# A change to a kernel

A Trainium2 kernel in raw Bass. Each change is traced through the code before it is run; then its result is given, and at the end why.

## The inputs

The reference program's inputs, by name, type and shape:

~~~text
x: float32 [4, 512, 256]
ctx_1024: float32 [4, 1601, 256]
mask_BxSxS2_ik1: int32 [4, 512, 1601]
g_xattn: float32 [1]
g_ffn: float32 [1]
L0_xattn_Wq: float32 [256, 256]
L0_xattn_bq: float32 [256]
L0_xattn_Wk: float32 [256, 256]
L0_xattn_bk: float32 [256]
L0_xattn_Wv: float32 [256, 256]
L0_xattn_bv: float32 [256]
L0_xattn_Wo: float32 [256, 256]
L0_xattn_bo: float32 [256]
L0_ffn_w1: float32 [1024, 256]
L0_ffn_b1: float32 [1024]
L0_ffn_w2: float32 [256, 1024]
L0_ffn_b2: float32 [256]
~~~

## The kernel

This version passes the check below. Parts that the changes do not touch are left out, as marked.

~~~python
from contextlib import ExitStack
import concourse.bass as bass
from concourse import mybir
ALU = mybir.AluOpType
ACT = mybir.ActivationFunctionType
AX_X = mybir.AxisListType.X
F32 = mybir.dt.float32
BF16 = mybir.dt.bfloat16
I32 = mybir.dt.int32
P = 128
B, S, D = 4, 512, 256
SK = 1601
H, DH = 16, 16
F = 1024
DC = D // P
QT = S // P
FC = F // P
KT = -(-SK // P)
KLAST = SK - (KT - 1) * P
HG = 4
NG = H // HG
GR = HG * DH
PARTS = 3
# ... lines 24 to 30 left out
KEY_BLOCKS = [(k, min(512, SK - k)) for k in range(0, SK, 512)]
# ... lines 32 to 35 left out
    return KLAST if kt == KT - 1 else P
def layernorm_scales(nc, v, mean_var, rstd, var_ready, std_ready, step, base, index):
    nc.vector.tensor_scalar(rstd[:, :, 0], mean_var[:, :, 1], LN_EPS, None, ALU.add).then_inc(var_ready, 1)
# ... lines 39 to 45 stand in the diff
            return es.enter_context(nc.sbuf_tensor(name, shape, dt))
        def sem(name):
            return es.enter_context(nc.semaphore(name))
        wq_s, wk_s, wv_s = sb("wq_s", [P, DC, D]), sb("wk_s", [P, DC, D]), sb("wv_s", [P, DC, D])
        bq_s, bk_s, bv_s = sb("bq_s", [P, DC]), sb("bk_s", [P, DC]), sb("bv_s", [P, D])
        x_s, xn, xT = sb("x_s", [P, QT, D]), sb("xn", [P, QT, D]), sb("xT", [P, DC, S])
        stats, mean_var, rstd = sb("stats", [P, QT, 6]), sb("mean_var", [P, QT, 2]), sb("rstd", [P, QT, 2])
        c_s, cT = sb("c_s", [P, KT, D]), sb("cT", [P, DC, SK])
        kp, krest = sb("kp", [P, PARTS, DC, SK], BF16), sb("krest", [P, DC, SK])
# ... lines 55 to 63 stand in the diff
        fill = sb("fill", [DH, SK + S], BF16)
        ps = es.enter_context(nc.psum_tensor("ps1", [P, 8, 512], F32))
        psb = ps[:, :, :].bitcast(BF16)
# ... lines 67 to 73 stand in the diff
        hi_ready, rest_ready, mid_ready, lo_ready = sem("hi_ready"), sem("rest_ready"), sem("mid_ready"), sem("lo_ready")
        bias_ready, wait_carrier = sem("bias_ready"), sem("wait_carrier1")
# ... lines 76 to 89 stand in the diff
        NJ, NA, NV, NS = len(jobs), len(jobs_act), len(jobs_dve), len(splits)
        ROW_STEPS = 6
        def job_done(b, job):
            return b * NJ + jobs.index(job) + 1
# ... lines 94 to 99 left out
        def operand(kind, m, kb):
            if kind == "q":
                return qp, qrest, bq_s, m, 0, S
            return kp, krest, bk_s, m, KEY_BLOCKS[kb][0], KEY_BLOCKS[kb][1]
# ... lines 104 to 111 stand in the diff
                    sp.dma_start(dst[:, :], src.rearrange("(c p) -> p c", p=P), allow_slow_non_contiguous=True).then_inc(weights_in, 16)
                sp.dma_start(bv_s[:, :], bv.rearrange("(a d) -> a d", a=1).to_broadcast([P, D])).then_inc(weights_in, 16)
                sp.wait_ge(consts_ready, 6)
                for h in range(HG):
                    sp.dma_start(ones_d[:, h, :], fill[:, 0:SK]).then_inc(fill_out, 16)
                    sp.dma_start(zeros_d[:, h, :], fill[:, SK:SK + S]).then_inc(fill_out, 16)
                def load_rows(b):
                    sp.wait_ge(xn_ready, b * QT)
                    sp.dma_start(x_s[:, :, :], x[b, :, :].rearrange("(t p) d -> p t d", p=P)).then_inc(x_in, 16)
                    if not first(b):
                        sp.wait_ge(filled, b * NJ - NJ + jobs.index(("cT", DC - 1, len(KEY_BLOCKS) - 1)) + 1)
                    sp.dma_start(c_s[:, 0:KT - 1, :], ctx_in[b, 0:(KT - 1) * P, :].rearrange("(t p) d -> p t d", p=P)).then_inc(c_in, 16)
                    sp.dma_start(c_s[0:KLAST, KT - 1, :], ctx_in[b, (KT - 1) * P:SK, :]).then_inc(c_in, 16)
# ... lines 125 to 144 stand in the diff
                load_rows(0)
                load_rows(1)
                store(0)
# ... lines 148 to 154 stand in the diff
                sp.wait_ge(v_out, B * NG * 16)
                sp.wait_ge(bias_out, B * 16)
                sp.wait_ge(biasT_out, B * 16)
            @block.gpsimd
            def _(pool):
                nc.gpsimd.memset(w["ident"][:, :], 0.0).then_inc(ident_step, 1)
# ... lines 161 to 171 left out
                def batch(b):
# ... lines 173 to 178 left out
                    for n, (kind, m, kb) in enumerate(splits):
                        parts, rest, _, m, c0, cn = operand(kind, m, kb)
                        pool.wait_ge(mid_ready, b * NS + n + 1)
                        nc.gpsimd.tensor_tensor(parts[:, 2, m, c0:c0 + cn], rest[:, m, c0:c0 + cn],
                                                parts[:, 1, m, c0:c0 + cn], ALU.subtract).then_inc(lo_ready, 1)
                        if n in (1, 3):
                            load_mask(2 + n // 2)
                batch(0)
                with nc.gpsimd.Fori(1, B) as b:
# ... lines 188 to 206 stand in the diff
                    n_split = 0
                    def round_mid(n):
                        kind, m, kb = splits[n]
                        parts, rest, _, m, c0, cn = operand(kind, m, kb)
                        act.wait_ge(rest_ready, b * NS + n + 1)
                        nc.scalar.activation(parts[:, 1, m, c0:c0 + cn], rest[:, m, c0:c0 + cn], ACT.Copy).then_inc(mid_ready, 1)
                    for n, (kind, i, kb) in enumerate(jobs):
# ... lines 214 to 236 left out
                        else:
                            parts, rest, bias_s, m, c0, cn = operand(kind, i, kb)
# ... lines 239 to 241 left out
                            nc.scalar.activation(parts[:, 0, m, c0:c0 + cn], ps[:, bank, 0:cn], ACT.Identity,
                                                 bias=bias_s[:, m:m + 1]).then_inc(hi_ready, 1)
# ... lines 244 to 246 left out
                            if n_split == NS:
                                round_mid(NS - 1)
# ... lines 249 to 268 stand in the diff
                    v.wait_ge(x_in, 16 * b + 16)
                    for t in range(QT):
# ... lines 271 to 277 left out
                    if not first(b):
                        v.wait_ge(filled, b * NJ - NJ + jobs.index(("xT", DC - 1, 0)) + 1)
                    for t in range(QT):
                        nc.vector.tensor_scalar(xn[:, t, :], x_s[:, t, :], mean_var[:, t, 0:1], rstd[:, t, 1:2],
                                                ALU.subtract, ALU.mult).then_inc(xn_ready, 1)
                    v.wait_ge(bias_out, 16 * b)
                    converted = 0
# ... lines 285 to 290 stand in the diff
                            nc.vector.scalar_tensor_tensor(rest[:, m, c0:c0 + cn], ps[:, bank, 0:cn], bias_s[:, m:m + 1],
                                                           parts[:, 0, m, c0:c0 + cn], ALU.add, ALU.subtract).then_inc(rest_ready, 1)
                            v.wait_ge(rest_ready, b * NS + n_split + 1)
                            v.sem_inc(dve_freed, 1)
# ... lines 295 to 300 left out
                        elif kind == "v":
# ... lines 302 to 305 left out
                            for t in range(tiles):
                                last = nc.vector.tensor_tensor(
                                    vals[0:r, i + t, :, 0:DH],
                                    ps[0:r, bank, t * D:(t + 1) * D].rearrange("p (h c) -> p h c", h=H),
# ... lines 310 to 315 stand in the diff
                    nc.vector.scalar_tensor_tensor(maskodd[:, :], masksum[:, :], -float(S), masksum[:, :],
                                                   ALU.add, ALU.mult).then_inc(row_step, 1)
                    v.wait_ge(row_step, step + 1)
                    nc.vector.tensor_reduce(same[:, 0:1], maskodd[:, :], AX_X, ALU.min).then_inc(row_step, 1)
                    v.wait_ge(row_step, step + 2)
                    nc.vector.tensor_scalar(w["mixed"][:, bass.ds(b, 1)], same[:, 0:1], 0.0, None, ALU.is_lt).then_inc(row_step, 1)
                    nc.vector.tensor_scalar(same[:, 1:2], same[:, 0:1], 0.0, MASKED, ALU.is_ge, ALU.mult).then_inc(row_step, 1)
                    v.wait_ge(row_step, step + 4)
                    nc.vector.tensor_scalar(maskrow[:, :], masksum[:, :], float(S), None, ALU.is_equal).then_inc(row_step, 1)
                    v.wait_ge(row_step, step + 5)
                    nc.vector.tensor_scalar(maskrow[:, :], maskrow[:, :], same[:, 1:2], None, ALU.mult).then_inc(row_step, 1)
# ... lines 327 to 347 stand in the diff
                        bank = n % 8
                        before, earlier = bank_before(n)
                        if not (earlier and first(b)):
                            if before in jobs_act:
                                pe.wait_ge(act_freed, b * NA + (jobs_act.index(before) + 1 - NA * earlier))
                            else:
                                pe.wait_ge(dve_freed, b * NV + (jobs_dve.index(before) + 1 - NV * earlier))
                        if kind == "cT":
# ... lines 356 to 362 stand in the diff
                                last = nc.tensor.transpose(ps[:, bank, q:q + r], c_s[0:r, (k0 + q) // P, i * P:(i + 1) * P],
                                                           w["ident"][0:r, 0:r])
                        elif kind == "xT":
                            pe.wait_ge(xn_ready, b * QT + QT)
                            for q in range(QT):
                                last = nc.tensor.transpose(ps[:, bank, q * P:(q + 1) * P], xn[:, q, i * P:(i + 1) * P], w["ident"][:, :])
                        elif kind == "q":
                            pe.wait_ge(act_freed, b * NA + jobs_act.index(("xT", DC - 1, 0)) + 1)
                            for c in range(DC):
                                last = nc.tensor.matmul(ps[:, bank, :], wq_s[:, c, i * P:(i + 1) * P], xT[:, c, :],
                                                        start=c == 0, stop=c == DC - 1)
                        elif kind == "k":
                            k0, kn = KEY_BLOCKS[kb]
                            for c in range(DC):
                                last = nc.tensor.matmul(ps[:, bank, 0:kn], wk_s[:, c, i * P:(i + 1) * P], cT[:, c, k0:k0 + kn],
                                                        start=c == 0, stop=c == DC - 1)
                        elif kind == "v":
                            for t in range(2 if i < KT - 1 else 1):
                                r = keys_in(i + t)
                                for c in range(DC):
                                    last = nc.tensor.matmul(ps[0:r, bank, t * D:(t + 1) * D], cT[:, c, (i + t) * P:(i + t) * P + r],
# ... lines 384 to 389 left out
                        else:
                            pe.wait_ge(bias_ready, b * QT + QT)
                            for t in range(2 if i < KT - 1 else 1):
                                r = keys_in(i + t)
                                for q in range(QT):
                                    last = nc.tensor.transpose(psb[0:r, bank, t * S + q * P:t * S + (q + 1) * P],
                                                               bias[:, q, (i + t) * P:(i + t) * P + r], w["ident16"][:, :])
                        last.then_inc(filled, 1)
# ... lines 398 to 403 stand in the diff
def order(next1, next2):
    chunks = [("C1", m) for m in range(EARLY, MC)] * next1 + [("C2", m) for m in range(EARLY)] * next2
# ... lines 406 to 425 left out
def units(steps):
    return [x for x in steps if x[0] in "ST"]
# ... lines 428 to 434 stand in the diff
            return es.enter_context(nc.sbuf_tensor(name, shape, dt))
        def sem(name):
            return es.enter_context(nc.semaphore(name))
        kst = [sb(f"kst{g}", [P, HG, SK], BF16) for g in range(NG)]
        qst = [sb(f"qst{g}", [P, HG, S], BF16) for g in range(NG)]
        vst = [sb(f"vst{g}", [P, KT, HG * 2 * DH]) for g in range(NG)]
        bias, biasT = sb("bias2", [P, QT, SK], BF16), sb("biasT2", [P, KT, S], BF16)
# ... lines 442 to 448 left out
        wo_s, bo_s, gate, b1_s, b2_s = w["wo"], w["bo"], w["gate"], w["b1"], w["b2"]
# ... lines 450 to 456 left out
        wo_zeroed, consts_in, gates_ready, biases_gated = sem("wo_zeroed"), sem("consts_in"), sem("gates_ready"), sem("biases_gated")
# ... lines 458 to 466 left out
        STEPS = 6
# ... lines 468 to 475 left out
        def load_stack(sp, g, gi, b):
            def rows(t, r0, r1):
# ... lines 478 to 491 left out
        with nc.Block() as block:
            @block.sync
            def _(sp):
                for g in range(NG):
                    for r0, filled_in in ((MAX_ROW, rows_in), (MASK_ROW, mask_rows_in)):
                        sp.dma_start(kst[g][r0:r0 + DH, :, :], ones_d[:, :, :]).then_inc(filled_in, 16)
                    sp.dma_start(qst[g][MASK_ROW:MASK_ROW + DH, :, :], zeros_d[:, :, :]).then_inc(mask_rows_in, 16)
                    sp.dma_start(qst[g][MAX_ROW + PARTS:P, :, :], zeros_d[1:1 + P - MAX_ROW - PARTS, :, :]).then_inc(rows_in, 16)
                    sp.wait_ge(mask_rows_in, (g + 1) * 32)
                    load_stack(sp, g, g, 0)
                sp.wait_ge(wo_zeroed, 1)
                for g in range(NG):
# ... lines 504 to 510 stand in the diff
                    sp.dma_start(gate[:, k:k + 1], src.rearrange("(a d) -> a d", a=1).to_broadcast([P, 1])).then_inc(consts_in, 16)
                max_rows_in(sp, 0, 1)
# ... lines 513 to 531 left out
            def _(pool):
                for qt in range(QT):
                    pool.dma_start(bias[:, qt, :], bias_d[0, :, qt, :]).then_inc(bias_in[qt], 16)
                pool.dma_start(biasT[:, :, :], biasT_d[0, :, :, :]).then_inc(biasT_in, 16)
                nc.gpsimd.memset(wo_s[:, :, :], 0.0).then_inc(wo_zeroed, 1)
# ... lines 537 to 542 stand in the diff
                    pool.dma_start(sums_d[b, g * HG:(g + 1) * HG, :], outs[DH::2 * DH, g % 2, :]).then_inc(out_stored[g % 2], 16)
                def next_bias(b, qt):
                    pool.wait_ge(max_taken, (b * NG + NG - 1) * MC + (qt + 1) * HG * NCH)
                    pool.dma_start(bias[:, qt, :], bias_d[b + 1, :, qt, :]).then_inc(bias_in[qt], 16)
# ... lines 547 to 566 left out
            def _(act):
                def copy_maxima(b_unit, n):
# ... lines 569 to 575 stand in the diff
                    for g in range(NG):
                        for step in units(group_steps(last, g)):
                            if step[0] == "T":
                                act.wait_ge(max_in, (b * NG + g + 1) * PARTS * 16)
# ... lines 580 to 594 left out
            def _(v):
# ... lines 596 to 604 left out
                def split_max(g, gi):
                    base = gi * STEPS
# ... lines 607 to 679 left out
                        last = nc.tensor.matmul(ps_s[0:r, n % RING, :], w["ident16"][0:r, 0:r], biasT[0:r, kt, :],
                                                start=False, stop=True)
# ... lines 682 to 729 left out
def finish(nc, w, x, heads_d, sums_d, recips_d, out):
    with ExitStack() as es:
        def sb(name, shape, dt=F32):
            return es.enter_context(nc.sbuf_tensor(name, shape, dt))
        def sem(name):
            return es.enter_context(nc.semaphore(name))
        wo_s, bo_s, gate, b1_s, b2_s = w["wo"], w["bo"], w["gate"], w["b1"], w["b2"]
        sums, recips = sb("sums3", [P, H * S // P]), sb("recips3", [P, H * S // P])
        heads, recip = sb("heads", [P, 2, NG, S]), sb("recip", [P, 2, NG, S])
# ... lines 739 to 745 stand in the diff
        ps_h = es.enter_context(nc.psum_tensor("ps_h", [P, 4, S], F32))
        init = sem("init3")
        sums_in, recips_ready, recips_out = sem("sums_in3"), sem("recips_ready"), sem("recips_out3")
# ... lines 749 to 756 stand in the diff
            def _(sp):
                def load_batch(b):
# ... lines 759 to 761 left out
                    sp.dma_start(heads[:, b % 2, :, :], heads_d[b * NG:(b + 1) * NG, :, :].rearrange("g p c -> p g c")).then_inc(heads_in[b % 2], 16)
                    for h in range(HG):
                        src = recips_d[b, :, :].rearrange("(a g h) s -> a h g s", a=1, h=HG)[:, h, :, :].to_broadcast([DH, NG, S])
# ... lines 765 to 771 stand in the diff
                sp.dma_start(recips_d[B - 1, :, :].rearrange("h s -> (h s)").rearrange("(p c) -> p c", p=P), recips[:, :]).then_inc(recips_out, 16)
                load_batch(2)
                sp.wait_ge(recips_out, 16)
# ... lines 775 to 781 stand in the diff
                        nc.gpsimd.tensor_tensor(heads[:, b % 2, g, :], heads[:, b % 2, g, :], recip[:, b % 2, g, :], ALU.mult).then_inc(scaled, 1)
                def add_biases(b):
                    pool.wait_ge(x_in[b % 2], 16 * (b // 2) + 16)
                    for t in range(QT):
                        last = nc.gpsimd.tensor_tensor(xb[:, b, t, :], x_s[:, b % 2, t, :], bo_s[:, :], ALU.add)
# ... lines 787 to 792 left out
                for b in range(B):
                    pool.wait_ge(x1_ready, (b + 1) * QT)
                    for t in range(QT):
# ... lines 796 to 803 stand in the diff
            def _(act):
                for b in range(B):
# ... lines 806 to 825 stand in the diff
                        v.wait_ge(x1_ready, b * QT + t + 1)
                        nc.vector.bn_stats(stats[:, t, :], x1[:, b, t, :]).then_inc(ln_step, 1)
                    v.wait_ge(ln_step, base + QT)
                    for t in range(QT):
                        nc.vector.bn_aggr(mean_var[:, t, :], stats[:, t, :]).then_inc(ln_step, 1)
                    v.wait_ge(ln_step, base + 2 * QT)
                    layernorm_scales(nc, v, mean_var, rstd, var_ready, std_ready, ln_step, base + 2 * QT + 1, b)
# ... lines 833 to 864 stand in the diff
                    pe.wait_ge(xn_ready, (b + 1) * QT)
                    if b:
                        pe.wait_ge(xT_ready, b * DC)
                    for c in range(DC):
                        for t in range(QT):
                            last = nc.tensor.transpose(ps_t[:, c, t * P:(t + 1) * P], xn[:, b, t, c * P:(c + 1) * P], w["ident"][:, :])
                        last.then_inc(transposed, 1)
                def widen(b):
                    pe.wait_ge(xT_ready, (b + 1) * DC)
# ... lines 874 to 893 stand in the diff
                    if b + 1 < B:
                        transposes(b + 1)
# ... lines 896 to 899 left out
def gated_cross_attention_block(nc, x, ctx_in, mask, g_attn, g_ffn, wq, bq, wk, bk, wv, bv, wo, bo, w1, b1, w2, b2, out):
    def dram(name, shape, dt=F32):
        return nc.dram_tensor(name, shape, dt, kind="Internal").ap()
    kparts_d = dram("kparts_d", (B * NG, PARTS, DH, HG, SK), BF16)
    qparts_d = dram("qparts_d", (B * NG, PARTS, DH, HG, S), BF16)
    values_d = dram("values_d", (B * NG, P, KT, HG * 2 * DH))
# ... lines 906 to 911 stand in the diff
    with ExitStack() as es:
        w = {
            "ident": es.enter_context(nc.sbuf_tensor("ident", [P, P], F32)),
            "ident16": es.enter_context(nc.sbuf_tensor("ident16", [P, P], BF16)),
            "wo": es.enter_context(nc.sbuf_tensor("wo_s", [P, NG, D], F32)),
            "bo": es.enter_context(nc.sbuf_tensor("bo_s", [P, D], F32)),
# ... lines 918 to 930 stand in the diff
        "L0_xattn_Wv", "L0_xattn_bv", "L0_xattn_Wo", "L0_xattn_bo", "L0_ffn_w1", "L0_ffn_b1", "L0_ffn_w2", "L0_ffn_b2"]
def kernel(**inputs):
# ... lines 933 to 946 left out
~~~

## The check

Each version is built for the chip and then run in the instruction-level simulator with its race detector on. The run must end, and the outputs must be finite and agree with the reference within bounds. A version can fail by a data race, a semaphore race, a deadlock, NaN or inf, wrong values, a read of memory that it has not written, or a refusal by the build. The simulator fills memory that was never written with NaN and refuses most reads of bytes that still belong to an earlier tile.

## Change 1, to the kernel above

~~~diff
--- before.py
+++ after.py
@@ -39,7 +39,7 @@
     v.wait_ge(std_ready, index + 1)
     nc.vector.reciprocal(rstd[:, :, 1], rstd[:, :, 0]).then_inc(step, 1)
     v.wait_ge(step, base)
-def prepare(nc, w, x, ctx_in, mask, wq, bq, wk, bk, wv, bv, w1, w2, kparts_d, qparts_d, values_d, bias_d, biasT_d,
+def prepare(nc, w, x, ctx_in, mask, wq, bq, wk, bk, wv, bv, w1, w2, alpha2_d, kparts_d, qparts_d, values_d, bias_d, biasT_d,
             maskrow_d, ones_d, zeros_d):
     with ExitStack() as es:
         def sb(name, shape, dt=F32):
@@ -55,9 +55,11 @@
         qp, qrest = sb("qp", [P, PARTS, DC, S], BF16), sb("qrest", [P, DC, S])
         vals = sb("vals", [P, KT, H, 2 * DH])
         m_s, bias, biasT = sb("m_s", [P, 2, SK], I32), sb("bias", [P, QT, SK], BF16), sb("biasT", [P, KT, S], BF16)
-        w1_s = cT[:, :, :].rearrange("p a b -> p (a b)")[:, 0:FC * D].rearrange("p (c d) -> p c d", c=FC)
-        w2_s = krest[:, :, :].rearrange("p a b -> p (a b)")[:, 0:DC * F].rearrange("p (c d) -> p c d", c=DC)
-        a1, a2 = sb("a1", [P, FC]), sb("a2", [P, DC])
+        w1_s = c_s[:, 0:FC, :]
+        w2_s = m_s[:, :, 0:F].bitcast(F32)
+        s1 = krest[:, 0, :].bitcast(BF16)[:, 0:FC * D].rearrange("p (c d) -> p c d", c=FC)
+        s2 = krest[:, 1, :].bitcast(BF16)[:, 0:DC * F].rearrange("p (c d) -> p c d", c=DC)
+        a1, a2 = w["a1"], sb("a2", [P, DC])
         ones16 = sb("ones16", [P, 2], BF16)
         masksum, maskodd, maskrow = sb("masksum", [1, SK]), sb("maskodd", [1, SK]), sb("maskrow", [1, SK], BF16)
         same = sb("same", [1, 2])
@@ -67,7 +69,7 @@
         weights_in, ffn_in = sem("weights_in"), sem("ffn_in")
         ident_step, consts_ready = sem("ident_step"), sem("consts_ready")
         alpha_sum, alpha_ready, sign_ready = sem("alpha_sum"), sem("alpha_ready"), sem("sign_ready")
-        ffn_scaled, ffn_tr, ffn_kept = sem("ffn_scaled"), sem("ffn_tr"), sem("ffn_kept")
+        ffn_tr, ffn_kept, alpha_out = sem("ffn_tr"), sem("ffn_kept"), sem("alpha_out")
         x_in, c_in, m_in = sem("x_in"), sem("c_in"), [sem("m_in0"), sem("m_in1")]
         ln_step, var_ready, std_ready, xn_ready = sem("ln_step"), sem("var_ready"), sem("std_ready"), sem("xn_ready")
         filled, act_freed, dve_freed = sem("filled"), sem("act_freed"), sem("dve_freed")
@@ -76,14 +78,14 @@
         row_step, row_out, fill_out = sem("row_step"), sem("row_out"), sem("fill_out")
         qk_out, v_out, bias_out, biasT_out = sem("qk_out"), sem("v_out"), sem("bias_out"), sem("biasT_out")
         jobs = [("cT", c, kb) for kb in range(len(KEY_BLOCKS)) for c in range(DC)]
-        jobs += [("xT", c, 0) for c in range(DC)]
-        jobs += [("q", m, 0) for m in range(DC)]
         jobs += [("k", m, kb) for m in range(DC) for kb in range(len(KEY_BLOCKS))]
         pairs = list(range(0, KT, 2))
         for kt in pairs:
             jobs += [("v", kt, 0), ("m", kt, 0)]
             if kt // 2 >= 1 and kt // 2 <= len(KEY_BLOCKS):
                 jobs += [("sum", 0, kt // 2 - 1)]
+        jobs += [("xT", c, 0) for c in range(DC)]
+        jobs += [("q", m, 0) for m in range(DC)]
         jobs_act = [j for j in jobs if j[0] in ("cT", "xT", "m", "sum")]
         jobs_dve = [j for j in jobs if j[0] in ("q", "k", "v")]
         splits = [j for j in jobs if j[0] in ("q", "k")]
@@ -104,8 +106,6 @@
         with nc.Block() as block:
             @block.sync
             def _(sp):
-                sp.dma_start(w1_s, w1.rearrange("(c p) d -> p c d", p=P)).then_inc(ffn_in, 16)
-                sp.dma_start(w2_s, w2.rearrange("(c p) d -> p c d", p=P)).then_inc(ffn_in, 16)
                 for dst, src in ((wq_s, wq), (wk_s, wk), (wv_s, wv)):
                     sp.dma_start(dst[:, :, :], src.rearrange("(c p) d -> p c d", p=P)).then_inc(weights_in, 16)
                 for dst, src in ((bq_s, bq), (bk_s, bk)):
@@ -125,20 +125,22 @@
                 def store(b):
                     sp.wait_ge(bias_ready, b * QT + QT)
                     sp.dma_start(bias_d[b, :, :, :], bias[:, :, :]).then_inc(bias_out, 16)
-                    for m in range(DC):
-                        sp.wait_ge(lo_ready, b * NS + splits.index(("k", m, len(KEY_BLOCKS) - 1)) + 1)
-                        for g in (2 * m, 2 * m + 1):
-                            rows = slice(GR * (g % 2), GR * (g % 2) + GR)
-                            for part in range(PARTS):
-                                sp.dma_start(kparts_d[b * NG + g, part, :, :, :].rearrange("d h c -> h d c"),
-                                             kp[rows, part, m, :]).then_inc(qk_out, 16)
-                                sp.dma_start(qparts_d[b * NG + g, part, :, :, :].rearrange("d h c -> h d c"),
-                                             qp[rows, part, m, :]).then_inc(qk_out, 16)
-                    sp.wait_ge(dve_freed, b * NV + NV)
+                    for kind, parts, dram in (("k", kp, kparts_d), ("q", qp, qparts_d)):
+                        if kind == "q":
+                            store_values(b)
+                        for m in range(DC):
+                            sp.wait_ge(lo_ready, b * NS + splits.index((kind, m, len(KEY_BLOCKS) - 1 if kind == "k" else 0)) + 1)
+                            for g in (2 * m, 2 * m + 1):
+                                rows = slice(GR * (g % 2), GR * (g % 2) + GR)
+                                for part in range(PARTS):
+                                    sp.dma_start(dram[b * NG + g, part, :, :, :].rearrange("d h c -> h d c"),
+                                                 parts[rows, part, m, :]).then_inc(qk_out, 16)
+                def store_values(b):
+                    sp.wait_ge(dve_freed, b * NV + jobs_dve.index(("v", pairs[-1], 0)) + 1)
                     for g in range(NG):
                         sp.dma_start(values_d[b * NG + g, :, :, :],
                                      vals[:, :, HG * g:HG * (g + 1), :].rearrange("p t h c -> p t (h c)")).then_inc(v_out, 16)
-                    sp.wait_ge(act_freed, b * NA + NA)
+                    sp.wait_ge(act_freed, b * NA + jobs_act.index(("m", pairs[-1], 0)) + 1)
                     sp.dma_start(biasT_d[b, :, :, :], biasT[:, :, :]).then_inc(biasT_out, 16)
                     sp.wait_ge(row_step, b * ROW_STEPS + ROW_STEPS)
                     sp.dma_start(maskrow_d[bass.ds(b, 1), :], maskrow[:, :]).then_inc(row_out, 16)
@@ -148,7 +150,14 @@
                 with nc.sync.Fori(1, B - 1) as b:
                     load_rows(b + 1)
                     store(b)
+                sp.wait_ge(filled, (B - 1) * NJ + jobs.index(("cT", DC - 1, len(KEY_BLOCKS) - 1)) + 1)
+                sp.dma_start(w1_s, w1.rearrange("(c p) d -> p c d", p=P)).then_inc(ffn_in, 16)
+                sp.wait_ge(bias_ready, B * QT)
+                sp.dma_start(w2_s, w2.rearrange("(c p) d -> p c d", p=P)).then_inc(ffn_in, 16)
                 store(B - 1)
+                sp.wait_ge(alpha_ready, 2)
+                sp.dma_start(alpha2_d.rearrange("(c p) -> p c", p=P), a2[:, :], allow_slow_non_contiguous=True).then_inc(alpha_out, 16)
+                sp.wait_ge(alpha_out, 16)
                 sp.wait_ge(fill_out, 2 * HG * 16)
                 sp.wait_ge(row_out, B * 16)
                 sp.wait_ge(qk_out, B * NG * PARTS * 2 * 16)
@@ -188,19 +197,6 @@
                     batch(b)
             @block.scalar
             def _(act):
-                act.wait_ge(ffn_in, 32)
-                act.wait_ge(alpha_sum, 2)
-                nc.scalar.activation(w1_s, w1_s, ACT.Sign).then_inc(sign_ready, 1)
-                nc.scalar.activation(w2_s, w2_s, ACT.Sign).then_inc(sign_ready, 1)
-                for n in range(2 * DC * 2):
-                    act.wait_ge(ffn_tr, n + 1)
-                    if n < 2 * DC:
-                        dst = w["w1T"][:, n // 2, (n % 2) * 512:(n % 2 + 1) * 512]
-                        src = ps[:, n, :]
-                    else:
-                        k = n - 2 * DC
-                        dst, src = w["w2T"][:, 2 * k:2 * k + 2, :], ps[:, n, :].rearrange("p (a d) -> p a d", a=2)
-                    nc.scalar.activation(dst, src, ACT.Copy).then_inc(ffn_kept, 1)
                 def batch(b):
                     act.wait_ge(var_ready, b + 1)
                     nc.scalar.activation(rstd[:, :, 0], rstd[:, :, 0], ACT.Sqrt).then_inc(std_ready, 1)
@@ -249,20 +245,16 @@
                 batch(0)
                 with nc.scalar.Fori(1, B) as b:
                     batch(b)
+                act.wait_ge(ffn_in, 32)
+                act.wait_ge(lo_ready, B * NS)
+                nc.scalar.activation(s1, w1_s, ACT.Sign).then_inc(sign_ready, 1)
+                nc.scalar.activation(s2, w2_s, ACT.Sign).then_inc(sign_ready, 1)
+                for n in range(2 * DC):
+                    act.wait_ge(ffn_tr, n + 1)
+                    dst = w["w1T"][:, n, :] if n < DC else w["w2T"][:, 4 * (n - DC):4 * (n - DC) + 4, :].rearrange("p a d -> p (a d)")
+                    nc.scalar.activation(dst, psb[:, n, :], ACT.Copy).then_inc(ffn_kept, 1)
             @block.vector
             def _(v):
-                v.wait_ge(ffn_in, 32)
-                nc.vector.tensor_reduce(a1[:, :], w1_s, AX_X, ALU.add, apply_absolute_value=True).then_inc(alpha_sum, 1)
-                nc.vector.tensor_reduce(a2[:, :], w2_s, AX_X, ALU.add, apply_absolute_value=True).then_inc(alpha_sum, 1)
-                v.wait_ge(alpha_sum, 2)
-                nc.vector.tensor_scalar(a1[:, :], a1[:, :], 1.0 / D, None, ALU.mult).then_inc(alpha_ready, 1)
-                nc.vector.tensor_scalar(a2[:, :], a2[:, :], 1.0 / F, None, ALU.mult).then_inc(alpha_ready, 1)
-                v.wait_ge(alpha_ready, 2)
-                v.wait_ge(sign_ready, 2)
-                for c in range(FC):
-                    nc.vector.tensor_scalar(w1_s[:, c, :], w1_s[:, c, :], a1[:, c:c + 1], None, ALU.mult).then_inc(ffn_scaled, 1)
-                for c in range(DC):
-                    nc.vector.tensor_scalar(w2_s[:, c, :], w2_s[:, c, :], a2[:, c:c + 1], None, ALU.mult).then_inc(ffn_scaled, 1)
                 v.wait_ge(weights_in, 6 * 16)
                 v.wait_ge(consts_ready, 6)
                 def batch(b):
@@ -285,6 +277,8 @@
                     n_split = 0
                     for n, (kind, i, kb) in enumerate(jobs):
                         bank = n % 8
+                        if kind == "xT" and i == 0:
+                            mask_row(b)
                         if kind in ("q", "k"):
                             parts, rest, bias_s, m, c0, cn = operand(kind, i, kb)
                             v.wait_ge(hi_ready, b * NS + n_split + 1)
@@ -310,6 +304,7 @@
                                     bv_s[0:r, :].rearrange("p (h c) -> p h c", h=H), ALU.add)
                                 if t == tiles - 1:
                                     last.then_inc(dve_freed, 1)
+                def mask_row(b):
                     step = b * ROW_STEPS
                     v.wait_ge(act_freed, b * NA + jobs_act.index(("sum", 0, len(KEY_BLOCKS) - 1)) + 1)
                     v.wait_ge(row_out, b * 16)
@@ -327,21 +322,15 @@
                 batch(0)
                 with nc.vector.Fori(1, B) as b:
                     batch(b)
+                v.wait_ge(ffn_in, 32)
+                nc.vector.tensor_reduce(a1[:, :], w1_s, AX_X, ALU.add, apply_absolute_value=True).then_inc(alpha_sum, 1)
+                nc.vector.tensor_reduce(a2[:, :], w2_s, AX_X, ALU.add, apply_absolute_value=True).then_inc(alpha_sum, 1)
+                v.wait_ge(alpha_sum, 2)
+                nc.vector.tensor_scalar(a1[:, :], a1[:, :], 1.0 / D, None, ALU.mult).then_inc(alpha_ready, 1)
+                nc.vector.tensor_scalar(a2[:, :], a2[:, :], 1.0 / F, None, ALU.mult).then_inc(alpha_ready, 1)
             @block.tensor
             def _(pe):
                 pe.wait_ge(consts_ready, 6)
-                pe.wait_ge(ffn_scaled, FC + DC)
-                for n in range(2 * DC):
-                    for q in range(4):
-                        c = (n % 2) * 4 + q
-                        last = nc.tensor.transpose(ps[:, n, q * P:(q + 1) * P], w1_s[:, c, (n // 2) * P:(n // 2 + 1) * P], w["ident"][:, :])
-                    last.then_inc(ffn_tr, 1)
-                for n in range(2 * DC):
-                    for q in range(4):
-                        f, c = 2 * n + q // 2, q % 2
-                        last = nc.tensor.transpose(ps[:, 2 * DC + n, q * P:(q + 1) * P], w2_s[:, c, f * P:(f + 1) * P], w["ident"][:, :])
-                    last.then_inc(ffn_tr, 1)
-                pe.wait_ge(ffn_kept, 4 * DC)
                 pe.wait_ge(weights_in, 6 * 16)
                 def batch(b):
                     for n, (kind, i, kb) in enumerate(jobs):
@@ -356,7 +345,7 @@
                             if n == 0:
                                 pe.wait_ge(c_in, 32 * b + 32)
                             if n == 0 and not first(b):
-                                pe.wait_ge(dve_freed, b * NV)
+                                pe.wait_ge(dve_freed, b * NV - NV + jobs_dve.index(("v", pairs[-1], 0)) + 1)
                             k0, kn = KEY_BLOCKS[kb]
                             for q in range(0, kn, P):
                                 r = min(P, kn - q)
@@ -398,6 +387,18 @@
                 batch(0)
                 with nc.tensor.Fori(1, B) as b:
                     batch(b)
+                pe.wait_ge(sign_ready, 2)
+                pe.wait_ge(act_freed, B * NA)
+                pe.wait_ge(dve_freed, B * NV)
+                for n in range(DC):
+                    for c in range(FC):
+                        last = nc.tensor.transpose(psb[:, n, c * P:(c + 1) * P], s1[:, c, n * P:(n + 1) * P], w["ident16"][:, :])
+                    last.then_inc(ffn_tr, 1)
+                for n in range(DC):
+                    for q in range(8):
+                        f, c = 4 * n + q // 2, q % 2
+                        last = nc.tensor.transpose(psb[:, DC + n, q * P:(q + 1) * P], s2[:, c, f * P:(f + 1) * P], w["ident16"][:, :])
+                    last.then_inc(ffn_tr, 1)
 MC = QT * HG * NCH
 EARLY = 10
 LATE = 4
@@ -428,7 +429,7 @@
 RING = 3
 UNITS = KT * HG + 1
 BATCH_UNITS = NG * UNITS
-def attend(nc, w, g_attn, g_ffn, wo, bo, b1, b2, kparts_d, qparts_d, values_d, bias_d, biasT_d, maskrow_d, ones_d, zeros_d,
+def attend(nc, w, g_attn, g_ffn, wo, bo, b1, b2, alpha2_d, kparts_d, qparts_d, values_d, bias_d, biasT_d, maskrow_d, ones_d, zeros_d,
            heads_d, sums_d, recips_d):
     with ExitStack() as es:
         def sb(name, shape, dt=F32):
@@ -504,7 +505,7 @@
                     for h in range(HG):
                         r0 = (g * HG + h) * DH
                         sp.dma_start(wo_s[2 * DH * h:2 * DH * h + DH, g, :], wo[r0:r0 + DH, :]).then_inc(consts_in, 16)
-                for dst, src in ((bo_s, bo), (b2_s, b2)):
+                for dst, src in ((bo_s, bo), (b2_s, b2), (w["a2"], alpha2_d)):
                     sp.dma_start(dst[:, :], src.rearrange("(a d) -> a d", a=1).to_broadcast([P, D])).then_inc(consts_in, 16)
                 sp.dma_start(b1_s[:, :], b1.rearrange("(c p) -> p c", p=P), allow_slow_non_contiguous=True).then_inc(consts_in, 16)
                 for k, src in enumerate((g_attn, g_ffn)):
@@ -537,6 +538,7 @@
                 pool.wait_ge(gates_ready, 1)
                 nc.gpsimd.tensor_scalar(bo_s[:, :], bo_s[:, :], gate[:, 0:1], None, ALU.mult).then_inc(biases_gated, 1)
                 nc.gpsimd.tensor_scalar(b2_s[:, :], b2_s[:, :], gate[:, 1:2], None, ALU.mult).then_inc(biases_gated, 1)
+                nc.gpsimd.tensor_scalar(w["a2"][:, :], w["a2"][:, :], gate[:, 1:2], None, ALU.mult).then_inc(biases_gated, 1)
                 def store(b, g):
                     pool.wait_ge(out_kept, b * NG + g + 1)
                     pool.dma_start(heads_d[b * NG + g, :, :], outs[:, g % 2, :]).then_inc(out_stored[g % 2], 16)
@@ -569,7 +571,7 @@
                     act.wait_ge(scored, b_unit + n + 1)
                     nc.scalar.activation(mrows[:, :], ps_tr[0:PARTS * QT * HG, n % RING, 0:P], ACT.Copy).then_inc(freed, 1)
                 copy_maxima(0, 0)
-                act.wait_ge(consts_in, (NG * HG + 5) * 16)
+                act.wait_ge(consts_in, (NG * HG + 6) * 16)
                 nc.scalar.activation(gate[:, :], gate[:, :], ACT.Tanh).then_inc(gates_ready, 1)
                 def batch(b, last):
                     n = 0
@@ -739,7 +741,8 @@
         x_s, xb = sb("x3", [P, 2, QT, D]), sb("xb3", [P, B, QT, D])
         x1, xn = sb("x1", [P, B, QT, D]), sb("xn3", [P, B, QT, D])
         stats, mean_var, rstd = sb("stats3", [P, QT, 6]), sb("mean_var3", [P, QT, 2]), sb("rstd3", [P, QT, 2])
-        xT, hT = sb("xT3", [P, 2, DC, S]), sb("hT3", [P, 2, FC, S])
+        xT, xrest = sb("xT3", [P, 2, PARTS, DC, S], BF16), sb("xrest3", [P, DC, S])
+        hT, h, hrest = sb("hT3", [P, 2, PARTS, FC, S], BF16), sb("h3", [P, 4, S]), sb("hrest3", [P, 4, S])
         y = sb("y3", [P, 2, QT, D])
         ps_y = es.enter_context(nc.psum_tensor("ps_y", [P, 2, S], F32))
         ps_t = es.enter_context(nc.psum_tensor("ps_xt", [P, 2, S], F32))
@@ -749,8 +752,9 @@
         heads_in, x_in = [sem("heads_in0"), sem("heads_in1")], [sem("x_in0"), sem("x_in1")]
         scaled, projected, xb_ready, x1_ready = sem("scaled"), sem("projected"), sem("xb_ready"), sem("x1_ready")
         ln_step, var_ready, std_ready, xn_ready = sem("ln_step3"), sem("var_ready3"), sem("std_ready3"), sem("xn_ready3")
-        xb2_ready, transposed, xT_ready, hidden, gelu_ready, added, y_ready = (
-            sem("xb2_ready"), sem("transposed"), sem("xT_ready"), sem("hidden"), sem("gelu_ready"), sem("added"), sem("y_ready"))
+        xb2_ready, transposed, xT_ready, hidden, gelu_ready, added, y_ready, x_step, y_step = (
+            sem("xb2_ready"), sem("transposed"), sem("xT_ready"), sem("hidden"), sem("gelu_ready"), sem("added"), sem("y_ready"), sem("x_step"), sem("y_step"))
+        h_hi, h_rest, h_mid, h_lo = sem("h_hi"), sem("h_rest"), sem("h_mid"), sem("h_lo")
         y_out = [sem("y_out0"), sem("y_out1")]
         with nc.Block() as block:
             @block.sync
@@ -765,7 +769,7 @@
                         sp.dma_start(recip[2 * DH * h:2 * DH * h + DH, b % 2, :, :], src).then_inc(heads_in[b % 2], 16)
                     sp.dma_start(x_s[:, b % 2, :, :], x[b, :, :].rearrange("(t p) d -> p t d", p=P)).then_inc(x_in[b % 2], 16)
                 sp.dma_start(sums[:, :], sums_d[B - 1, :, :].rearrange("h s -> (h s)").rearrange("(p c) -> p c", p=P)).then_inc(sums_in, 16)
-                sp.wait_ge(init, 1)
+                sp.wait_ge(init, 2)
                 load_batch(0)
                 load_batch(1)
                 sp.wait_ge(recips_ready, 1)
@@ -775,7 +779,10 @@
                 load_batch(3)
             @block.gpsimd
             def _(pool):
-                nc.gpsimd.memset(recip[:, :, :, :], 0.0).then_inc(init, 1)
+                nc.gpsimd.memset(recip[:, 0, :, :], 0.0).then_inc(init, 1)
+                def store(b):
+                    pool.wait_ge(y_ready, (b + 1) * QT)
+                    pool.dma_start(out[b, :, :].rearrange("(t p) d -> p t d", p=P), y[:, b % 2, :, :]).then_inc(y_out[b % 2], 16)
                 def scale_heads(b):
                     pool.wait_ge(heads_in[b % 2], (HG + 1) * 16 * (b // 2) + (HG + 1) * 16)
                     for g in range(NG):
@@ -796,8 +803,12 @@
                         last = nc.gpsimd.tensor_tensor(xb[:, b, t, :], x1[:, b, t, :], b2_s[:, :], ALU.add)
                     last.then_inc(xb2_ready, 1)
                 for b in range(B):
-                    pool.wait_ge(y_ready, (b + 1) * QT)
-                    pool.dma_start(out[b, :, :].rearrange("(t p) d -> p t d", p=P), y[:, b % 2, :, :]).then_inc(y_out[b % 2], 16)
+                    for f in range(FC):
+                        pool.wait_ge(h_mid, b * FC + f + 1)
+                        nc.gpsimd.tensor_tensor(hT[:, b % 2, 2, f, :], hrest[:, f % 4, :], hT[:, b % 2, 1, f, :], ALU.subtract).then_inc(h_lo, 1)
+                    if b:
+                        store(b - 1)
+                store(B - 1)
                 for stored in y_out:
                     pool.wait_ge(stored, B // 2 * 16)
             @block.scalar
@@ -806,20 +817,21 @@
                     act.wait_ge(var_ready, b + 1)
                     nc.scalar.activation(rstd[:, :, 0], rstd[:, :, 0], ACT.Sqrt).then_inc(std_ready, 1)
                 for b in range(B):
-                    if b >= 2:
-                        act.wait_ge(added, (b - 1) * QT)
                     for f in range(FC):
                         act.wait_ge(hidden, b * FC + f + 1)
-                        nc.scalar.activation(hT[:, b % 2, f, :], ps_h[:, f % 4, :], ACT.Gelu, bias=b1_s[:, f:f + 1]).then_inc(gelu_ready, 1)
+                        if b * FC + f >= 4:
+                            act.wait_ge(h_rest, b * FC + f - 3)
+                        nc.scalar.activation(h[:, f % 4, :], ps_h[:, f % 4, :], ACT.Gelu, bias=b1_s[:, f:f + 1], scale=w["a1"][:, f:f + 1]).then_inc(gelu_ready, 1)
             @block.vector
             def _(v):
+                nc.vector.memset(recip[:, 1, :, :], 0.0).then_inc(init, 1)
                 v.wait_ge(sums_in, 16)
                 nc.vector.reciprocal(recips[:, :], sums[:, :]).then_inc(recips_ready, 1)
                 for b in range(B):
                     v.wait_ge(xb_ready, b + 1)
                     for t in range(QT):
                         v.wait_ge(projected, b * QT + t + 1)
-                        nc.vector.scalar_tensor_tensor(x1[:, b, t, :], ps_y[:, t % 2, 0:D], gate[:, 0:1], xb[:, b, t, :],
+                        nc.vector.scalar_tensor_tensor(x1[:, b, t, :], ps_h[:, t, 0:D], gate[:, 0:1], xb[:, b, t, :],
                                                        ALU.mult, ALU.add).then_inc(x1_ready, 1)
                     base = b * (2 * QT + 1)
                     for t in range(QT):
@@ -833,32 +845,58 @@
                     for t in range(QT):
                         nc.vector.tensor_scalar(xn[:, b, t, :], x1[:, b, t, :], mean_var[:, t, 0:1], rstd[:, t, 1:2],
                                                 ALU.subtract, ALU.mult).then_inc(xn_ready, 1)
-                def keep_xT(b):
+                def split_xT(b):
                     if b >= 2:
                         v.wait_ge(hidden, (b - 1) * FC)
                     for c in range(DC):
+                        base = (b * DC + c) * 3
                         v.wait_ge(transposed, b * DC + c + 1)
-                        nc.vector.tensor_copy(xT[:, b % 2, c, :], ps_t[:, c, :]).then_inc(xT_ready, 1)
-                keep_xT(0)
-                for b in range(B):
-                    if b + 1 < B:
-                        keep_xT(b + 1)
+                        nc.vector.tensor_copy(xT[:, b % 2, 0, c, :], ps_t[:, c, :]).then_inc(x_step, 1)
+                        v.wait_ge(x_step, base + 1)
+                        nc.vector.tensor_tensor(xrest[:, c, :], ps_t[:, c, :], xT[:, b % 2, 0, c, :], ALU.subtract).then_inc(x_step, 1)
+                        v.wait_ge(x_step, base + 2)
+                        nc.vector.tensor_copy(xT[:, b % 2, 1, c, :], xrest[:, c, :]).then_inc(x_step, 1)
+                        v.wait_ge(x_step, base + 3)
+                        nc.vector.tensor_tensor(xT[:, b % 2, 2, c, :], xrest[:, c, :], xT[:, b % 2, 1, c, :], ALU.subtract).then_inc(xT_ready, 1)
+                def split_h(b):
+                    if b >= 2:
+                        v.wait_ge(added, (b - 1) * QT)
+                    for f in range(FC):
+                        n = b * FC + f
+                        v.wait_ge(gelu_ready, n + 1)
+                        nc.vector.tensor_copy(hT[:, b % 2, 0, f, :], h[:, f % 4, :]).then_inc(h_hi, 1)
+                        v.wait_ge(h_hi, n + 1)
+                        if n >= 4:
+                            v.wait_ge(h_lo, n - 3)
+                        nc.vector.tensor_tensor(hrest[:, f % 4, :], h[:, f % 4, :], hT[:, b % 2, 0, f, :], ALU.subtract).then_inc(h_rest, 1)
+                        v.wait_ge(h_rest, n + 1)
+                        nc.vector.tensor_copy(hT[:, b % 2, 1, f, :], hrest[:, f % 4, :]).then_inc(h_mid, 1)
+                def add_up(b):
                     v.wait_ge(xb2_ready, b + 1)
                     if b >= 2:
                         v.wait_ge(y_out[b % 2], b // 2 * 16)
                     for t in range(QT):
                         v.wait_ge(added, b * QT + t + 1)
-                        nc.vector.scalar_tensor_tensor(y[:, b % 2, t, :], ps_y[:, t % 2, 0:D], gate[:, 1:2], xb[:, b, t, :],
-                                                       ALU.mult, ALU.add).then_inc(y_ready, 1)
+                        nc.vector.tensor_tensor(y[:, b % 2, t, :], ps_y[:, t % 2, 0:D], w["a2"][:, :], ALU.mult).then_inc(y_step, 1)
+                        v.wait_ge(y_step, b * QT + t + 1)
+                        nc.vector.tensor_tensor(y[:, b % 2, t, :], y[:, b % 2, t, :], xb[:, b, t, :], ALU.add).then_inc(y_ready, 1)
+                split_xT(0)
+                for b in range(B):
+                    if b + 1 < B:
+                        split_xT(b + 1)
+                    split_h(b)
+                    if b:
+                        add_up(b - 1)
+                add_up(B - 1)
             @block.tensor
             def _(pe):
                 for b in range(B):
                     pe.wait_ge(scaled, (b + 1) * NG)
                     for t in range(QT):
-                        if b * QT + t >= 2:
-                            pe.wait_ge(x1_ready, b * QT + t - 1)
+                        if b:
+                            pe.wait_ge(x1_ready, b * QT + t - 3)
                         for g in range(NG):
-                            last = nc.tensor.matmul(ps_y[:, t % 2, 0:D], heads[:, b % 2, g, t * P:(t + 1) * P], wo_s[:, g, :],
+                            last = nc.tensor.matmul(ps_h[:, t, 0:D], heads[:, b % 2, g, t * P:(t + 1) * P], wo_s[:, g, :],
                                                     start=g == 0, stop=g == NG - 1)
                         last.then_inc(projected, 1)
                 def transposes(b):
@@ -874,20 +912,22 @@
                     for f in range(FC):
                         if b * FC + f >= 4:
                             pe.wait_ge(gelu_ready, b * FC + f - 3)
+                        elif f == 0:
+                            pe.wait_ge(x1_ready, B * QT)
                         for c in range(DC):
-                            last = nc.tensor.matmul(ps_h[:, f % 4, :], w["w1T"][:, c, f * P:(f + 1) * P], xT[:, b % 2, c, :],
-                                                    start=c == 0, stop=c == DC - 1)
+                            for part in range(PARTS):
+                                last = nc.tensor.matmul(ps_h[:, f % 4, :], w["w1T"][:, c, f * P:(f + 1) * P], xT[:, b % 2, part, c, :],
+                                                        start=c == 0 and part == 0, stop=c == DC - 1 and part == PARTS - 1)
                         last.then_inc(hidden, 1)
                 def narrow(b):
-                    pe.wait_ge(gelu_ready, (b + 1) * FC)
-                    for t in range(QT):
-                        if b == 0 and t < 2:
-                            pe.wait_ge(x1_ready, B * QT)
-                        else:
-                            pe.wait_ge(y_ready, b * QT + t - 1)
+                    pe.wait_ge(h_lo, (b + 1) * FC)
+                    for t in range(QT):
+                        if b * QT + t >= 2:
+                            pe.wait_ge(y_step, b * QT + t - 1)
                         for f in range(FC):
-                            last = nc.tensor.matmul(ps_y[:, t % 2, 0:D], hT[:, b % 2, f, t * P:(t + 1) * P], w["w2T"][:, f, :],
-                                                    start=f == 0, stop=f == FC - 1)
+                            for part in range(PARTS):
+                                last = nc.tensor.matmul(ps_y[:, t % 2, 0:D], hT[:, b % 2, part, f, t * P:(t + 1) * P], w["w2T"][:, f, :],
+                                                        start=f == 0 and part == 0, stop=f == FC - 1 and part == PARTS - 1)
                         last.then_inc(added, 1)
                 transposes(0)
                 for b in range(B):
@@ -906,6 +946,7 @@
     bias_d = dram("bias_d", (B, P, QT, SK), BF16)
     biasT_d = dram("biasT_d", (B, P, KT, S), BF16)
     heads_d = dram("heads_d", (B * NG, P, S))
+    alpha2_d = dram("alpha2_d", (D,))
     sums_d, recips_d = dram("sums_d", (B, H, S)), dram("recips_d", (B, H, S))
     ones_d, zeros_d = dram("ones_d", (DH, HG, SK), BF16), dram("zeros_d", (DH, HG, S), BF16)
     maskrow_d = dram("maskrow_d", (B, SK), BF16)
@@ -918,13 +959,15 @@
             "gate": es.enter_context(nc.sbuf_tensor("gate", [P, 2], F32)),
             "b1": es.enter_context(nc.sbuf_tensor("b1_s", [P, FC], F32)),
             "b2": es.enter_context(nc.sbuf_tensor("b2_s", [P, D], F32)),
+            "a1": es.enter_context(nc.sbuf_tensor("a1", [P, FC], F32)),
+            "a2": es.enter_context(nc.sbuf_tensor("a2row", [P, D], F32)),
             "mixed": es.enter_context(nc.sbuf_tensor("mixed", [1, B], I32)),
-            "w1T": es.enter_context(nc.sbuf_tensor("w1T", [P, DC, F], F32)),
-            "w2T": es.enter_context(nc.sbuf_tensor("w2T", [P, FC, D], F32)),
+            "w1T": es.enter_context(nc.sbuf_tensor("w1T", [P, DC, F], BF16)),
+            "w2T": es.enter_context(nc.sbuf_tensor("w2T", [P, FC, D], BF16)),
         }
-        prepare(nc, w, x, ctx_in, mask, wq, bq, wk, bk, wv, bv, w1, w2, kparts_d, qparts_d, values_d, bias_d, biasT_d, maskrow_d,
+        prepare(nc, w, x, ctx_in, mask, wq, bq, wk, bk, wv, bv, w1, w2, alpha2_d, kparts_d, qparts_d, values_d, bias_d, biasT_d, maskrow_d,
                 ones_d, zeros_d)
-        attend(nc, w, g_attn, g_ffn, wo, bo, b1, b2, kparts_d, qparts_d, values_d, bias_d, biasT_d, maskrow_d, ones_d, zeros_d,
+        attend(nc, w, g_attn, g_ffn, wo, bo, b1, b2, alpha2_d, kparts_d, qparts_d, values_d, bias_d, biasT_d, maskrow_d, ones_d, zeros_d,
                heads_d, sums_d, recips_d)
         finish(nc, w, x, heads_d, sums_d, recips_d, out)
 _INS = ["x", "ctx_1024", "mask_BxSxS2_ik1", "g_xattn", "g_ffn", "L0_xattn_Wq", "L0_xattn_bq", "L0_xattn_Wk", "L0_xattn_bk",
~~~

### Trace

1. The diff, hunk by hunk.
- `prepare` takes `alpha2_d`.
- `w1_s` becomes `c_s[:, 0:FC, :]` and `w2_s` becomes `m_s[:, :, 0:F]` seen as F32. BF16 `s1`, `s2` lie in `krest`, and `a1` is `w["a1"]`.
- Semaphore `ffn_scaled` goes, `alpha_out` comes.
- `jobs` moves xT and q to the end, so `splits` runs k then q.
- `store` is reordered, with `store_values` between k and q.
- The FFN preparation on SP, ACT, DVE and PE moves after the batches. `mask_row` moves before job xT0.
- The first cT wait on `dve_freed` changes.
- `attend` loads and gates `w["a2"]`; the `consts_in` total is +6.
- `finish` has three-part BF16 `xT`, `hT`, new `xrest`, `h`, `hrest`, projections in `ps_h`, split memset of `recip`, new semaphores, and reordered stores.
- Top level: `alpha2_d`, `a1`, `a2row`, BF16 `w1T`, `w2T`.

2. Aliases. `c_s` holds 13 tiles of 256; FC is 8, so it fits. `m_s` rows have 1601 words, of which 1024 are used. One `krest` row is 1601 F32, or 3202 BF16; 2048 are used. All views are legal.

3. Who may still use `c_s` when w1 arrives? SP waits `filled >= 3*NJ + 8` (the last cT job is index 7). PE had waited `c_in` 128 before them, so both loads and reads are over. For `m_s`, SP waits `bias_ready, B * QT`; this is 16, all conversions. The conversion lines are left out, but that semaphore is what their completion counts.

4. `krest`. ACT waits `ffn_in` 32 (both DMAs complete) and `lo_ready, B * NS`. The Pool's low part is the last reader of each rest, and it follows `mid_ready`, which follows `rest_ready`. Writing `s1` and `s2` is therefore ordered. ACT and DVE both only read `w1_s`, `w2_s`, so dropping the `alpha_sum` wait on ACT is harmless.

5. Job order. List: cT 0-7, k 8-15, v0 16, m0 17, ..., sum3 29, v10 30, m10 31, v12 32, m12 33, xT 34-35, q 36-37. NJ 38, NV 17, NS 10. In batch 1, job 0 uses bank 0, last used by job 32 (v12, DVE index 14), so the wait is `17-17+15`, the same as the new explicit one. Job 4 follows q0 in bank 4 (DVE count 16), job 7 follows m10. Could ACT overwrite `cT` while v matmuls read it? ACT waits `filled` for the new job, and PE matmuls complete in program order, after the v jobs.

6. Does the reordering deadlock? `mask_row(b)` waits for sum3, job 29, ahead of xT0; nothing ACT needs for it comes from a later DVE job. `mask_row` is defined after `batch` but before `batch(0)` runs. SP's k store waits `lo_ready` 8 of the batch. If the middle rounding lags by one split, k7 is rounded at q0, needing no store of this batch. `store(b)` follows `load_rows(b+1)`, whose waits are `xn_ready` 4(b+1) and cT of batch b, both reached without `store(b)`. The m jobs need all four bias conversions; these are in left-out lines, as are the `qk_out` guards. Pool loads masks 2 and 3 at splits 1 and 3, now k splits before the m jobs, which shows no conflict.

7. Final transposes. PE waits `sign_ready` 2, `act_freed` B*NA, `dve_freed` B*NV, so all banks are free. n=0: eight 128-column BF16 blocks fill psb bank 0, 1024 columns. They give `w1T[:, 0, :]`. For w2, n=1, q=7: f=7, c=1, column 896 of the flattened `w2T[:, 4:8, :]`, which is f=7, d=128. Correct. ACT waits `ffn_tr` 1..4, matching four increments. Signs are exact in BF16; source, identity and PSUM output are BF16. Runs are even and aligned, as the Trainium skill's PSUM page requires of 2-byte transposes.

8. `ffn_kept` now has no waiter. Is ACT's last copy ordered with the next block? The blocks end before `attend` reuses PSUM, and the PE readers of `w1T` are a whole block later. The printed lines do not show what the block exit emits. This stays a residual risk, not a shown race.

9. Alpha. `a2[p, c]` is row c*128+p; the DMA to `alpha2_d` uses "(c p) -> p c" and waits `alpha_ready` 2, then SP waits `alpha_out` 16. `attend` broadcasts it into [P, D]. `consts_in`: 16 + 3 + 1 + 2 = 22 = NG*HG+6. Pool gates `a2` after `gates_ready`, itself after `consts_in`. No printed line waits `biases_gated`.

10. Space in `finish`, bytes per partition. `w`: about 16.2 K. heads+recip 32768, x3 8192, xb/x1/xn 49152, small 672, xT 12288, xrest 4096, hT 49152, h+hrest 16384, y 8192: 180896. The total is about 197100, below about 212,800 by over 15 KB. PSUM remains 2+2+4 banks.

11. Projection. b=1,t=0 waits `x1_ready` 1, the reader of bank 0; b=3,t=3 waits 12. Correct. `widen(0)` f=0 waits `x1_ready` 16 before reusing `ps_h`. `ps_y` is now untouched before `narrow(0)`, so t<2 needs no wait. t=2 waits `y_step` 1; b=1,t=0 waits 3, the reader of index 2.

12. `split_xT`: base 0: counts 1, 2, 3 are each waited before the dependent DVE read, which the Vector page of the Trainium skill demands since DRAIN is no fence. Last, b=3,c=1: base 21, through 24. `xrest` reuse follows `transposed`, which PE issues after `xT_ready` b*DC. `xT` slot reuse at b=2 waits `hidden` 8.

13. `split_h`: n=4 overwrites `hrest` slot 0 after `h_lo` 1; ACT overwrites `h` slot 0 after `h_rest` 1, and `h_hi` was waited before it. b=2 waits `added` 4 before reusing `hT`; Pool's part 2 follows by `h_mid`. PE waits `h_lo` 8(b+1), which carries parts 0 and 1. GpSimd operands are all SBUF.

14. Cycle check. DVE runs split_xT(b+1), split_h(b), add_up(b-1). If PE ran `narrow(0)` before `widen(1)`, t=2 would wait for add_up(0), behind split_h(1): a cycle. The driver's last four lines are left out; the printed lines do not establish that order. With the lagged order, narrow(0) after widen(1) is satisfied, and for b=3 split_h waits `added` 8, given by narrow(1). Pool's store(b-1) waits add_up(b-1), which needs only lows up to batch b. add_up(2) waits `y_out[0]` 16, from store(0) in Pool's trip 1.

15. Values. Gelu takes `scale=w["a1"][:, f:f+1]`, matching output partitions of block f. y = psum * (alpha2*gate) + xb, where xb = x1 + gated b2. The three BF16 parts keep FP32 precision. `y` in place waits `y_step`. `recip` halves are zeroed by two engines and SP waits `init` 2.

16. Nothing printed fails. The riskiest new access is the overlay of `s1`, `s2` on `krest`, closed by `act.wait_ge(lo_ready, B * NS)`. Residual doubts are the left-out PE driver order, the left-out conversion lines, and the block exit after `ffn_kept`. The forecast is a pass.

Verdict before the run: it passes the check (chance of passing: 77 in 100).

### Result

The version failed with a data race.

~~~text
RaceCondition: Single-core race (core 0)
READ(cT) without proper synchronization with prior op WRITE(cT) which is Activation instruction #3, but this READ is only synchronized with Activation instructions through #2.
Prior Instruction I-525 : ACT Activation wait:S[filled]>=2 out=[dt.float32@cT_set+1601:[[3202, 128], [1, 512]]] in=[dt.float32@ps1_set+512:[[4096, 128], [1, 512]], 0, 1, 0] func=ActivationFunctionType.Copy  update:S[act_freed]++1
Current Instruction I-1180 :  PE Matmult out=[dt.float32@ps1_set:[[4096, 128], [1, 512]]] in=[dt.float32@cT_set+1601:[[3202, 128], [1, 512]], dt.float32@wk_s_set+256:[[512, 128], [1, 128]]] start_tensor_calc=False stop_tensor_calc=True tile_size=(128, 128) tile_position=(0, 0)  update:S[filled]++1
~~~

## Trying a fix

The message names a PE matmul reading `cT` at offset 1601, which is chunk c=1, columns 0 to 511, with `wk_s`: the job ("k", 0, 0). The write is Activation #3, released by `filled` >= 2, the copy of job ("cT", 1, 0). PE is joined with Activation only through #2. The `k` branch has no wait for `cT`. Its bank wait at n=8 names job 0, so it asks `act_freed` for b * NA + 1 and covers chunk 0 only. Before, the `q` jobs stood ahead and waited for xT, which follows every cT copy. Moving xT and q to the end of `jobs` removed that cover. Each k job needs both chunks of its own key block, so the wait belongs in that branch: job ("cT", DC - 1, kb). The v jobs follow all k jobs and inherit the four blocks. The q branch keeps its own wait.

~~~diff
--- before.py
+++ after.py
@@ -362,4 +362,5 @@
                                                         start=c == 0, stop=c == DC - 1)
                         elif kind == "k":
+                            pe.wait_ge(act_freed, b * NA + jobs_act.index(("cT", DC - 1, kb)) + 1)
                             k0, kn = KEY_BLOCKS[kb]
                             for c in range(DC):
~~~

The waits ask `act_freed` for 2, 4, 6 and 8 above b * NA, and those ACT copies precede every k, m and sum job, so no cycle arises and each k matmul finds both chunks written. Batch b + 1 uses the same offsets. The patch adds no memory or increments. What remains is a fault hidden behind this one: the left-out PE driver order in `finish`, the left-out conversion lines, or the unwaited `ffn_kept`. A pass is likelier than not. Chance of passing: 82 in 100.

The patched version passed the check.

The run confirms the added wait in the `k` branch and shows no further fault; the patched version was not run on a chip. The patch cures the missing order. For job ("k", 0, 0) it orders slightly more than the reads need: the c = 0 matmul now also waits for chunk 1's copy. For m = 1 the wait asks for nothing new. That the bank wait at n=8 asks for b * NA + 1 rests on the left-out `bank_before`, though the result fits it. The k branch alone needed mending.

## Why change 1 failed

The rule, which the Trainium skill's overview supports: engines run in parallel, and only a semaphore orders an ACT write before a PE read. A wait that frees a bank orders the data read only where its count happens to reach the copy of that data.

In the passing kernel `pe.wait_ge(act_freed, b * NA + jobs_act.index(("xT", DC - 1, 0)) + 1)` came first and asked for b * NA + 10, which covered all eight cT copies for the later `k` jobs.

A chip is exposed too: the matmul may read unwritten `cT`, or the previous batch's.

The trace in hindsight. Step 5 left the gap. It listed "cT 0-7, k 8-15" and tested bank reuse between batches and "Could ACT overwrite `cT` while v matmuls read it?", the write-after-read direction. It did not ask who orders the cT copies before the first `k` read.

The printed `q` branch has the `act_freed` wait and the printed `k` branch had none. Setting each job's likely bank wait against the copies it reads would have settled it: counted above b * NA, jobs 8 to 11 wait for 1, 2, 3 and 4 but need 2, 4, 6 and 8. Jobs 12 to 15 wait for 5 to 8, which suffices. The patched version closes the gap for the first four.

Step 6 examined the reorder only for deadlock. Step 16's "Nothing printed fails" is false, and its choice of riskiest access, the `krest` overlay, missed the `k` read. The other counts recomputed (NJ 38, NV 17, 180896 bytes, 22 for `consts_in`) hold.

To carry over. When jobs in an in-order PE stream are reordered, list the waits inside each moved job and find which later jobs relied on them. For each job that now comes earlier, compare, for each semaphore that marks a write of its inputs, the value already waited with the value that the last such write produces.
